# A change to a kernel

A Trainium2 kernel in Tile for eight cores. Each change is traced through the code before it is run; then its result is given, and at the end why.

## The kernel

This version passes the check below.

~~~python
import math
import numpy as np
import concourse.bass as bass
import concourse.tile as tile
from concourse import mybir
BF = mybir.dt.bfloat16
F32 = mybir.dt.float32
AF = mybir.ActivationFunctionType
OP = mybir.AluOpType
AX = mybir.AxisListType
S, E, H, DH, NT = 1024, 128, 8, 16, 8
NEX, FF = 8, 512
ISC = 1.0 / math.sqrt(128.0)
NPRE = 0
BOUND2 = 64.0 * 75.0 * 75.0
def input_shard_spec():
    return {"L0_attn_inputs": (("core_a", "core_b", "hbm"), None, None)}
def _consts():
    import ml_dtypes
    bf = ml_dtypes.bfloat16
    p = np.arange(128)
    h, c = p // 16, p % 16
    ident = np.eye(128)
    bd = (h[:, None] == h[None, :]).astype(float)
    P0 = np.zeros((128, 2, 128))
    P1 = np.zeros((128, 2, 128))
    P2 = np.zeros((128, 2, 128))
    for i in range(128):
        g, hl = divmod(h[i], 4)
        P0[i, g, 32 * hl + c[i]] = 1
        P1[i, g, 32 * hl + 16 + c[i]] = 1
        if c[i] % 2 == 1:
            P2[i, g, 32 * hl + 16 + c[i] - 1] = -1
        else:
            P2[i, g, 32 * hl + 16 + c[i] + 1] = 1
    selE = np.zeros((128, 4))
    for r in range(128):
        if r % 32 < 16:
            selE[r, r // 32] = 1
    M = (p[:, None] > p[None, :]).astype(float)
    emask = np.ones((128, 64))
    emask[127, 56:64] = 0
    Mp = np.eye(128)
    Mp[0, :] = -1
    Mp[:, 0] = 0
    oneh = np.zeros((128, 1024))
    for e in range(8):
        oneh[e, 128 * e:128 * e + 128] = 1
    sel8 = np.zeros((128, 8))
    sel8[p, h] = 1
    small = np.concatenate(
        [ident, bd, P1.reshape(128, 256), P2.reshape(128, 256),
         -P2.reshape(128, 256), P0.reshape(128, 256), M, selE, emask, Mp, oneh, sel8], axis=1)
    offs = {}
    o = 0
    for n, w in [("ident", 128), ("bd", 128), ("P1", 256), ("P2", 256), ("P2n", 256), ("P0", 256),
                 ("M", 128), ("selE", 4), ("emask", 64), ("Mp", 128), ("oneh", 1024), ("sel8", 8)]:
        offs[n] = (o, w)
        o += w
    div = np.exp(np.arange(0, E, 2, dtype=np.float32) * np.float32(-math.log(10000.0) / E)).astype(np.float64)
    w = div[p // 2]
    n = np.arange(1026)
    C = np.cos(w[:, None] * n)
    Sn = np.sin(w[:, None] * n)
    PE = np.where((p % 2 == 0)[:, None], Sn, C)[:, :1024]
    trig = np.stack([C[:, 1023::-1], Sn[:, 1023::-1], C[:, 1:1025], Sn[:, 1:1025], PE])
    return small.astype(bf), offs, trig.astype(bf), ident.astype(np.float32)
def kernel(tc, ins, outs):
    nc = tc.nc
    out = outs[0][:, :, :]
    I = {k.replace("L0_attn_", "a_").replace("L0_ffn_", "f_"): v[(slice(None),) * len(v.shape)] for k, v in ins.items()}
    V, A, G, T, SY = nc.vector, nc.scalar, nc.gpsimd, nc.tensor, nc.sync
    small_np, offs, trig_np, id32_np = _consts()
    small_d = nc.inline_tensor(small_np, name="csmall")
    trig_d = nc.inline_tensor(trig_np, name="ctrig")
    id32_d = nc.inline_tensor(id32_np, name="cid32")
    from contextlib import ExitStack
    with ExitStack() as ctx:
        pool = ctx.enter_context(tc.sbuf_pool(name="pers", bufs=1))
        ps = ctx.enter_context(tc.psum_pool(name="ps", bufs=1))
        def sc(shape, dt=F32):
            return ps.tile(shape, dt, name="sc", tag="sc", bufs=3)
        def acc(shape, dt=F32):
            return ps.tile(shape, dt, name="acc", tag="acc", bufs=1)
        def cxt(shape, dt=F32):
            return ps.tile(shape, dt, name="cx", tag="cx", bufs=1)
        def t_(shape, dt, name):
            return pool.tile(shape, dt, name=name, tag=name)
        work = ctx.enter_context(tc.sbuf_pool(name="work", bufs=1))
        eps = t_([128, 4], F32, "eps")
        G.memset(eps[:, 0:1], 1e-10)
        G.memset(eps[:, 1:2], 1e-6)
        G.memset(eps[:, 2:3], 1e-5)
        G.memset(eps[:, 3:4], 1.0)
        junk = t_([128, 8], F32, "junk")
        A.activation(out=junk[:, 0:1], in_=eps[:, 3:4], func=AF.Sqrt)
        x_sb = t_([128, NT, E], BF, "x_sb")
        xv = I["a_inputs"][0].rearrange("(h p t) e -> h p t e", h=2, p=128)
        for hf in range(2):
            SY.dma_start(out=x_sb[:, 4 * hf:4 * hf + 4], in_=xv[hf])
        cs = t_([128, small_np.shape[1]], BF, "cs")
        wrep = t_([128, 4, 16], BF, "wrep")
        A.dma_start(out=cs[:, 0:256], in_=small_d[:, 0:256])
        for i, k in enumerate(["Wq", "Wk", "Wv", "Wp"]):
            A.dma_start(out=wrep[:, i, :], in_=I["a_" + k].unsqueeze(0).broadcast_to([8, 16, 16]))
        cols = t_([128, 6], BF, "cols")
        for i, k in enumerate(["ln_gamma", "ln_beta"]):
            SY.dma_start(out=cols[:, i:i + 1], in_=I["a_" + k].unsqueeze(1))
        for i, k in enumerate(["u_bias", "v_bias"]):
            SY.dma_start(out=cols[:, 2 + i:3 + i], in_=I["a_" + k].rearrange("h d -> (h d)").unsqueeze(1))
        for i, k in enumerate(["bq", "bk"]):
            G.dma_start(out=cols[:, 4 + i:5 + i], in_=I["a_" + k].unsqueeze(1).unsqueeze(0).broadcast_to([8, 16, 1]))
        trigs = [work.tile([128, 1024], BF, name="trig%d" % i, tag="gg", bufs=4) for i in range(4)] + [t_([128, 1024], BF, "trig4")]
        SY.dma_start(out=trigs[4][:], in_=trig_d[4])
        SY.dma_start(out=cs[:, 256:], in_=small_d[:, 256:])
        for i in range(4):
            SY.dma_start(out=trigs[i][:], in_=trig_d[i])
        def con(n):
            o, w = offs[n]
            return cs[:, o:o + w]
        bvb = t_([128, 16], BF, "bvb")
        SY.dma_start(out=bvb[:], in_=I["a_bv"].partition_broadcast(128))
        bob = t_([128, 128], BF, "bob")
        SY.dma_start(out=bob[:], in_=I["a_bo"].partition_broadcast(128))
        wo = t_([128, 128], BF, "wo")
        SY.dma_start(out=wo[:], in_=I["a_Wo"][:, :])
        id32 = t_([128, 128], F32, "id32")
        SY.dma_start(out=id32[:], in_=id32_d[:, :])
        rb = t_([128, 3, 64], BF, "rb")
        for i, k in enumerate(["br1", "ln_scale", "ln_bias"]):
            SY.dma_start(out=rb[:, i, :], in_=I["f_" + k].partition_broadcast(128))
        br2b = t_([128, 8], BF, "br2b")
        SY.dma_start(out=br2b[:], in_=I["f_br2"].partition_broadcast(128))
        wr1 = t_([128, 64], BF, "wr1")
        SY.dma_start(out=wr1[:], in_=I["f_Wr1"][:, :])
        wr2b = t_([128, 8], BF, "wr2b")
        for i in range(2):
            SY.dma_start(out=wr2b[64 * i:64 * i + 64, :], in_=I["f_Wr2"][:, :])
        b2s = t_([8, 128], BF, "b2s")
        SY.dma_start(out=b2s[:], in_=I["f_b2"][:, :])
        big = pool.tile([128, 16384], BF, name="w1r", tag="big", bufs=1)
        w1 = big[:, 0:8192].rearrange("p (e f) -> p e f", e=NEX)
        SY.dma_start(out=w1, in_=I["f_W1"].rearrange("e d f -> d e f"))
        w1c = big[:, 8192:16384].rearrange("p (e f) -> p e f", e=NEX)
        SY.dma_start(out=w1c, in_=I["f_W1"][:, 0, :].partition_broadcast(128))
        w2 = t_([128, NEX, 4, 128], BF, "w2")
        SY.dma_start(out=w2[:], in_=I["f_W2"].rearrange("e (c f) d -> f e c d", f=128))
        ident = con("ident")
        bd3 = con("bd").rearrange("p (h d) -> p h d", h=8)
        wbd = t_([128, 4, 8, 16], BF, "wbd")
        wpad = t_([128, 2, 8, 32], BF, "wpad")
        G.memset(wpad[:], 0.0)
        def wexp(dst, i):
            G.tensor_tensor(out=dst, in0=bd3, in1=wrep[:, i, :].unsqueeze(1).broadcast_to([128, 8, 16]), op=OP.mult)
        wexp(wbd[:, 0], 0)
        wexp(wpad[:, 1, :, 0:16], 1)
        wexp(wbd[:, 3], 3)
        wexp(wpad[:, 0, :, 0:16], 0)
        wexp(wbd[:, 2], 2)
        def ln_stats(src, t0, t1, st, mv):
            for t in range(t0, t1):
                V.bn_stats(out=st[:, t, :], in_=src[:, t, :])
            for t in range(t0, t1):
                V.bn_aggr(out=mv[:, t, :], in_=st[:, t, :])
        st0 = t_([128, NT, 6], F32, "st0")
        mv0 = t_([128, NT, 2], F32, "mv0")
        r0 = t_([128, NT], F32, "r0")
        zq = work.tile([128, 2048], BF, name="zq", tag="gT", bufs=3)
        z = zq[:, 0:1024].rearrange("p (t e) -> p t e", t=NT)
        xnT = t_([128, 1032], BF, "xnT")
        colf = t_([128, 8], F32, "colf")
        colb = t_([128, 2], BF, "colb")
        G.memset(xnT[:, 1024:1032], 0.0)
        for hf in range(2):
            ts = slice(4 * hf, 4 * hf + 4)
            ln_stats(x_sb, 4 * hf, 4 * hf + 4, st0, mv0)
            A.activation(out=r0[:, ts], in_=mv0[:, ts, 1], func=AF.Sqrt, scale=1.0 + 1e-5, bias=eps[:, 0:1])
            V.reciprocal(out=r0[:, ts], in_=r0[:, ts])
            for t in range(4 * hf, 4 * hf + 4):
                V.tensor_scalar(out=z[:, t], in0=x_sb[:, t], scalar1=mv0[:, t, 0:1], scalar2=r0[:, t:t + 1], op0=OP.subtract, op1=OP.mult)
            if hf == 0:
                V.tensor_copy(out=colf[:, 0:6], in_=cols[:])
                V.tensor_tensor(out=colf[:, 6:7], in0=colf[:, 4:5], in1=colf[:, 3:4], op=OP.add)
                V.tensor_tensor(out=colb[:, 0:1], in0=colf[:, 4:5], in1=colf[:, 2:3], op=OP.add)
                V.tensor_copy(out=colb[:, 1:2], in_=colf[:, 5:6])
            zp = sc([128, 4, 128], BF)
            for t in range(4):
                T.transpose(zp[:, t], z[:, 4 * hf + t], ident)
            A.activation(out=xnT[:, 512 * hf:512 * hf + 512].rearrange("e (p t) -> e t p", t=4), in_=zp[:], func=AF.Identity,
                         scale=colf[:, 0:1], bias=colf[:, 1:2])
        A.activation(out=junk[:, 1:2], in_=r0[:, 7:8], func=AF.Exp)
        wpT_ps = sc([128, 128], BF)
        T.transpose(wpT_ps[:], wbd[:, 3].rearrange("p h d -> p (h d)"), ident)
        wpT = t_([128, 128], BF, "wpT")
        V.tensor_copy(out=wpT[:], in_=wpT_ps[:])
        qh = zq[:, 1024:2048]
        a = t_([128, 1032], BF, "a")
        G.memset(a[:, 1024:1032], 0.0)
        tCA = work.tile([128, 1032], BF, name="tCA", tag="pt", bufs=8)
        tSA = work.tile([128, 1032], BF, name="tSA", tag="pt", bufs=8)
        tCB = work.tile([128, 1032], BF, name="tCB", tag="pt", bufs=8)
        tSB = work.tile([128, 1032], BF, name="tSB", tag="pt", bufs=8)
        G.memset(tCB[:, 1024:1032], 0.0)
        G.memset(tSB[:, 1024:1032], 0.0)
        QA = t_([128, 2, 1024], BF, "QA")
        QB = t_([128, 2, 1024], BF, "QB")
        K = t_([128, 2, 1032], BF, "K")
        G.memset(K[:, :, 1024:1032], 0.0)
        pbias = t_([128, 2, 2], F32, "pbias")
        def P(n, g):
            return con(n)[:, 128 * g:128 * g + 128]
        def wg(i, g):
            return wpad[:, i, 4 * g:4 * g + 4].rearrange("p h d -> p (h d)")
        H2 = [slice(0, 512), slice(512, 1024)]
        for sl in H2:
            qp = sc([128, 512])
            T.matmul(qp[:], lhsT=wbd[:, 0].rearrange("p h d -> p (h d)"), rhs=xnT[:, sl], start=True, stop=True)
            A.activation(out=qh[:, sl], in_=qp[:], func=AF.Identity, bias=colf[:, 6:7])
            ap_ = sc([128, 512])
            T.matmul(ap_[:], lhsT=wpT[:], rhs=qh[:, sl], start=True, stop=True)
            A.activation(out=a[:, sl], in_=ap_[:], func=AF.Copy)
            V.tensor_tensor(out=tCA[:, sl], in0=a[:, sl], in1=trigs[0][:, sl], op=OP.mult)
            V.tensor_tensor(out=tSA[:, sl], in0=a[:, sl], in1=trigs[1][:, sl], op=OP.mult)
        pb_ps = sc([128, 2, 2])
        for g in range(2):
            T.matmul(pb_ps[:, g, :], lhsT=P("P0", g), rhs=colb[:], start=(g == 0), stop=True, skip_group_check=True)
        V.tensor_copy(out=pbias[:], in_=pb_ps[:])
        for sl in H2:
            V.tensor_tensor(out=tSB[:, sl], in0=a[:, sl], in1=trigs[3][:, sl], op=OP.mult)
            V.tensor_tensor(out=tCB[:, sl], in0=a[:, sl], in1=trigs[2][:, sl], op=OP.mult)
        def projK(g, hf, eng=None):
            sl = H2[hf]
            kp = (sc if eng is not None else acc)([128, 512])
            T.matmul(kp[:], lhsT=wg(1, g), rhs=xnT[:, sl], start=True, stop=False)
            T.matmul(kp[:], lhsT=P("P1", g), rhs=trigs[4][:, sl], start=False, stop=True)
            if eng is not A:
                V.tensor_scalar(out=K[:, g, sl], in0=kp[:], scalar1=pbias[:, g, 1:2], scalar2=None, op0=OP.add)
            else:
                A.activation(out=K[:, g, sl], in_=kp[:], func=AF.Identity, bias=pbias[:, g, 1:2])
        def projQ(g, A_, hf, eng=None):
            sl = H2[hf]
            qp = (sc if eng is not None else acc)([128, 512])
            rs = sl if A_ else slice(512 * hf + 1, 512 * hf + 513)
            T.matmul(qp[:], lhsT=wg(0, g), rhs=xnT[:, sl], start=True, stop=False)
            T.matmul(qp[:], lhsT=P("P1", g), rhs=(tCA if A_ else tCB)[:, rs], start=False, stop=False)
            T.matmul(qp[:], lhsT=P("P2" if A_ else "P2n", g), rhs=(tSA if A_ else tSB)[:, rs], start=False, stop=True)
            dst = (QA if A_ else QB)[:, g, sl]
            if eng is None:
                V.tensor_scalar(out=dst, in0=qp[:], scalar1=pbias[:, g, 0:1], scalar2=None, op0=OP.add)
            else:
                A.activation(out=dst, in_=qp[:], func=AF.Identity, bias=pbias[:, g, 0:1])
        for hf in range(2):
            projK(0, hf, V)
        for hf in range(2):
            projQ(0, False, hf, A)
        for hf in range(2):
            projQ(0, True, hf, A)
        Vt = t_([128, NT, 8, 32], BF, "Vt")
        Vs = t_([128, NT, 8, 16], BF, "Vs")
        G.memset(Vt[:], 0.0)
        G.memset(Vt[:, :, :, 16:17], 1.0)
        wv = wbd[:, 2].rearrange("p h d -> p (h d)")
        bv4 = bvb[:].unsqueeze(1).broadcast_to([128, 32, 16])
        def projV(s, hfs=(0, 1), al=None):
            for hf in hfs:
                vp = (al or acc)([128, 4, 128])
                for t in range(4):
                    if s == 0:
                        cl = xnT[:, 512 * hf + 128 * t:512 * hf + 128 * t + 128]
                    else:
                        cl = xnT[:, 512 * hf + t + 1:512 * hf + t + 510:4]
                    T.matmul(vp[:, t], lhsT=cl, rhs=wv, start=(t == 0), stop=True, skip_group_check=True)
                dst = Vt[:, 4 * hf:4 * hf + 4, :, 0:16] if s == 0 else Vs[:, 4 * hf:4 * hf + 4]
                V.tensor_tensor(out=dst.rearrange("p t h d -> p (t h) d"), in0=vp[:].rearrange("p t (h d) -> p (t h) d", h=8), in1=bv4, op=OP.add)
        projV(0, al=sc)
        prod = t_([128, 2, 1024], BF, "prod")
        Es = t_([128, NT, 8], F32, "Es")
        xbo = t_([128, NT, 128], F32, "xbo")
        x2 = t_([128, NT, 128], F32, "x2")
        Mi = t_([128, 128], mybir.dt.int16, "Mi")
        V.tensor_copy(out=Mi[:], in_=con("M"))
        Mb = Mi[:].unsqueeze(1).broadcast_to([128, 8, 128])
        sdp = {}
        G.tensor_tensor(out=xbo[:], in0=x_sb[:], in1=bob[:].unsqueeze(1).broadcast_to([128, NT, 128]), op=OP.add)
        def sd_prod(g):
            V.tensor_tensor(out=prod[:, g], in0=QA[:, g], in1=K[:, g, 1:1025], op=OP.mult)
        def sd_mm():
            ep = acc([128, NT, 8])
            sdp[0] = ep
            for t in range(NT):
                o = 512 * (t // 4) + t % 4
                for g in range(2):
                    T.matmul(ep[:, t, 4 * g:4 * g + 4], lhsT=prod[:, g, o:o + 509:4], rhs=con("selE"), start=(t == 0 and g == 0), stop=True, skip_group_check=True)
            A.activation(out=Es[:], in_=ep[:], func=AF.Exp, scale=ISC)
        def sd_mask():
            V.tensor_tensor(out=Es[:], in0=Es[:], in1=con("emask").rearrange("p (t h) -> p t h", t=NT), op=OP.mult)
        sqt = {}
        sqs = {}
        nrm = t_([128, 4], F32, "nrm")
        nr1 = t_([1, 4], F32, "nr1")
        flag = t_([1, 1], mybir.dt.int32, "flag")
        def bound_sq(i):
            src = [a[:, 0:1024], QA[:, 0], QA[:, 1], K[:, 0, 0:1024], K[:, 1, 0:1024]][i]
            if i // 2 not in sqt:
                sqt[i // 2] = work.tile([128, 2048], BF, name="sq", tag="gT", bufs=3)
            sqs[i] = sqt[i // 2][:, 1024 * (i % 2):1024 * (i % 2) + 1024]
            V.tensor_tensor(out=sqs[i], in0=src, in1=src, op=OP.mult)
        bps = {}
        def bound_mm():
            bp = acc([128, 3, 8, 8])
            for t in range(NT):
                for i in range(5):
                    o = ((i + 1) // 2, 4 * ((i + 1) % 2)) if i else (0, 0)
                    w = 4 if i else 8
                    T.matmul(bp[:, o[0], t, o[1]:o[1] + w], lhsT=sqs[i][:, 128 * t:128 * t + 128], rhs=con("selE") if i else con("sel8"),
                             start=(t == 0 and i == 0), stop=True, skip_group_check=True)
            V.tensor_reduce(out=nrm[:, 0:3], in_=bp[:].rearrange("p i t h -> p i (t h)"), op=OP.max, axis=AX.X)
        def bound_fin():
            np_ = acc([1, 3, 128])
            for i in range(3):
                T.transpose(np_[:, i], nrm[:, i:i + 1], id32[:])
            V.tensor_reduce(out=nr1[:, 0:3], in_=np_[:], op=OP.max, axis=AX.X)
            V.tensor_tensor(out=nr1[:, 1:2], in0=nr1[:, 1:2], in1=nr1[:, 2:3], op=OP.mult)
            V.scalar_tensor_tensor(out=nr1[:, 3:4], in0=nr1[:, 0:1], scalar=8.0, in1=nr1[:, 1:2], op0=OP.mult, op1=OP.add)
            V.tensor_scalar(out=flag[:], in0=nr1[:, 3:4], scalar1=BOUND2, scalar2=None, op0=OP.is_le)
        w1p = t_([128, NEX, 2 * FF], BF, "w1p")
        def prep_w1(e, j):
            sl_ = slice(512 * j, 512 * j + 512)
            G.tensor_tensor(out=w1p[:, e, sl_], in0=w1[:, e, sl_], in1=w1c[:, e, sl_], op=OP.subtract)
            if j == 1:
                SY.dma_start(out=w1p[0:1, e], in_=I["f_b1"][e:e + 1, :])
        def segs_of(qf, kt):
            d = kt - 4 * qf
            if 0 <= d < 4:
                sg = []
                if d > 0:
                    sg.append((QB, 0, 0, 128 * d))
                if d < 3:
                    sg.append((QA, 128 * d, 128 * (d + 1), 512 - 128 * (d + 1)))
                return sg, 384
            return [(QA if d < 0 else QB, 0, 0, 512)], 512
        pts = {}
        def score_mm(qf, g, kt, prs):
            q0 = 512 * qf
            segs, n = segs_of(qf, kt)
            sps = {pr: sc([128, 2, 512]) for pr in prs}
            for si, (Qx, po, qo, w) in enumerate(segs):
                for pr in prs:
                    for j in range(2):
                        rr = slice(64 * pr + 32 * j, 64 * pr + 32 * j + 32)
                        T.matmul(sps[pr][:, j, po:po + w], lhsT=K[rr, g, 128 * kt:128 * kt + 128], rhs=Qx[rr, g, q0 + qo:q0 + qo + w],
                                 start=(si == 0), stop=True, skip_group_check=True)
            return sps
        def score_exp(qf, g, kt, pr, sp):
            n = segs_of(qf, kt)[1]
            pt_ = work.tile([128, 1032], BF, name="pt", tag="pt", bufs=8)
            pt = pt_[:, 0:1024].rearrange("p (j q) -> p j q", j=2)
            A.activation(out=pt[:, :, 0:n], in_=sp[:, :, 0:n], func=AF.Exp, scale=ISC)
            qc = 128 * kt - 1 - 512 * qf
            if 0 <= qc < 512:
                G.memset(pt[0:1, :, qc:qc + 1], 0.0)
            pts[qf, g, kt, 2 * pr] = pt[:, 0]
            pts[qf, g, kt, 2 * pr + 1] = pt[:, 1]
        def diag_mm(qf, g, pr):
            q0 = 512 * qf
            sb_ = sc([128, 2, 512])
            sa_ = sc([128, 2, 512])
            for tl, Qx in ((sb_, QB), (sa_, QA)):
                for t in range(4):
                    for j in range(2):
                        rr = slice(64 * pr + 32 * j, 64 * pr + 32 * j + 32)
                        tt = slice(q0 + 128 * t, q0 + 128 * t + 128)
                        T.matmul(tl[:, j, 128 * t:128 * t + 128], lhsT=K[rr, g, tt], rhs=Qx[rr, g, tt], start=(t == 0), stop=True, skip_group_check=True)
            V.copy_predicated(out=sa_[:].rearrange("p j (t q) -> p (j t) q", t=4), mask=Mb, data=sb_[:].rearrange("p j (t q) -> p (j t) q", t=4))
            return sa_
        def diag_exp(qf, g, pr, sa_):
            pt = work.tile([128, 8, 128], BF, name="ptd", tag="ptd", bufs=4)
            A.activation(out=pt[:].rearrange("p a q -> p (a q)"), in_=sa_[:].rearrange("p j q -> p (j q)"), func=AF.Exp, scale=ISC)
            G.affine_select(out=pt[:], in_=pt[:], pattern=[[0, 8], [-1, 128]], compare_op=OP.not_equal, fill=0.0, base=-1, channel_multiplier=1)
            for j in range(2):
                pts[qf, g, "d", 2 * pr + j] = pt[:, 4 * j:4 * j + 4].rearrange("p t q -> p (t q)")
        cxs = {}
        cTs = {}
        def pv(qf, g, u, first, last):
            if first:
                cxs[qf, g] = cxt([128, 512])
            cx = cxs[qf, g]
            if u == "d":
                sgl = [(4 * qf + t, 128 * t, 128 * t, 128) for t in range(4)]
            else:
                sgl = [(u, po, qo, w) for (_, po, qo, w) in segs_of(qf, u)[0]]
            for si, (kt, po, qo, w) in enumerate(sgl):
                for hl in range(4):
                    T.matmul(cx[32 * hl:32 * hl + 32, qo:qo + w], lhsT=Vt[:, kt, 4 * g + hl, :], rhs=pts[qf, g, u, hl][:, po:po + w],
                             start=(first and si == 0), stop=last, skip_group_check=True)
            if last:
                if g == 0:
                    cTs[qf] = work.tile([128, 2, 512], BF, name="cT", tag="cT", bufs=2)
                V.tensor_copy(out=cTs[qf][:, g], in_=cx[:])
        cnT = [t_([128, 4, 128], BF, "cnT%d" % i) for i in range(2)]
        def post_a(qf):
            for _ in post_ag(qf):
                pass
        def post_ag(qf):
            cT = cTs[qf]
            ts = slice(4 * qf, 4 * qf + 4)
            ev = work.tile([128, 4, 8, 16], F32, name="ev", tag="ev", bufs=2)
            G.tensor_tensor(out=ev[:].rearrange("p t h d -> p (t h) d"), in0=Vs[:, ts].rearrange("p t h d -> p (t h) d"),
                            in1=Es[:, ts].rearrange("p t h -> p (t h)").unsqueeze(2).broadcast_to([128, 32, 16]), op=OP.mult)
            ctp = acc([128, 4, 8, 32], BF)
            for t in range(4):
                for g in range(2):
                    T.transpose(ctp[:, t, 4 * g:4 * g + 4].rearrange("p h d -> p (h d)"), cT[:, g, t:t + 509:4], ident)
            den = work.tile([128, 4, 8], F32, name="den", tag="den", bufs=2)
            V.tensor_tensor(out=den[:], in0=ctp[:, :, :, 16], in1=Es[:, ts], op=OP.add)
            V.reciprocal(out=den[:], in_=den[:])
            yield
            V.tensor_tensor(out=ev[:].rearrange("p t h d -> p (t h) d"), in0=ctp[:, :, :, 0:16].rearrange("p t h d -> p (t h) d"),
                            in1=ev[:].rearrange("p t h d -> p (t h) d"), op=OP.add)
            cn = work.tile([128, 4, 128], BF, name="cn", tag="cn", bufs=2)
            V.tensor_tensor(out=cn[:].rearrange("p t (h d) -> p (t h) d", h=8), in0=ev[:].rearrange("p t h d -> p (t h) d"),
                            in1=den[:].rearrange("p t h -> p (t h)").unsqueeze(2).broadcast_to([128, 32, 16]), op=OP.mult)
            yield
            cnp = acc([128, 4, 128], BF)
            for t in range(4):
                T.transpose(cnp[:, t], cn[:, t], ident)
            V.tensor_copy(out=cnT[qf][:], in_=cnp[:])
        mhalf = t_([128, 64], F32, "mhalf")
        G.memset(mhalf[:], -0.5)
        wr1f = t_([128, 64], F32, "wr1f")
        V.tensor_copy(out=wr1f[:], in_=wr1[:])
        wr2 = t_([128, 2, 8], F32, "wr2")
        G.memset(wr2[:], 0.0)
        for i in range(2):
            V.tensor_scalar(out=wr2[64 * i:64 * i + 64, i], in0=wr2b[64 * i:64 * i + 64, :], scalar1=0.5, scalar2=None, op0=OP.mult)
        zT1 = [t_([128, 512], BF, "zT1_%d" % i) for i in range(2)]
        wTs = [t_([8, 512], BF, "wTs_%d" % i) for i in range(2)]
        R = {}
        def rt(n, shape, dt=F32):
            return work.tile(shape, dt, name=n, tag=n, bufs=1)
        def rsqrt4(dst, src, e):
            V.tensor_scalar(out=dst, in0=src, scalar1=e, scalar2=None, op0=OP.add)
            G.tensor_tensor(out=dst, in0=dst, in1=mhalf[:, 0:4], op=OP.pow)
        def post_b(hf):
            ts = slice(4 * hf, 4 * hf + 4)
            op_ = acc([128, 4, 128])
            for t in range(4):
                T.matmul(op_[:, t], lhsT=cnT[hf][:, t], rhs=wo[:], start=(t == 0), stop=True, skip_group_check=True)
            V.tensor_tensor(out=x2[:, ts], in0=op_[:], in1=xbo[:, ts], op=OP.add)
        def rbb(i):
            return rb[:, i, :].unsqueeze(1).broadcast_to([128, 4, 64])
        def router(hf):
            for _ in router_g(hf):
                pass
        def router_g(hf):
            st2, mv2, r2 = rt("st2", [128, 4, 6]), rt("mv2", [128, 4, 2]), rt("r2", [128, 4])
            z2 = rt("z2", [128, 4, 128])
            xh = x2[:, 4 * hf:4 * hf + 4]
            ln_stats(xh, 0, 4, st2, mv2)
            rsqrt4(r2[:], mv2[:, :, 1], 1e-5)
            yield
            for t in range(4):
                V.tensor_scalar(out=z2[:, t], in0=xh[:, t], scalar1=mv2[:, t, 0:1], scalar2=r2[:, t:t + 1], op0=OP.subtract, op1=OP.mult)
            yield
            zp = acc([128, 4, 128])
            for t in range(4):
                T.transpose(zp[:, t], z2[:, t], id32[:])
            zf = rt("zf", [128, 4, 128])
            V.tensor_copy(out=zf[:], in_=zp[:])
            V.tensor_copy(out=zT1[hf][:], in_=zf[:].rearrange("p a b -> p (a b)"))
            G.memset(zT1[hf][0:1, :], 1.0)
            yield
            hp = acc([128, 4, 64])
            for t in range(4):
                T.matmul(hp[:, t], lhsT=zf[:, t], rhs=wr1f[:], start=(t == 0), stop=True, skip_group_check=True)
            hs = rt("hs", [128, 4, 64])
            V.tensor_tensor(out=hs[:], in0=hp[:], in1=rbb(0), op=OP.add)
            st3, mv3, r3 = rt("st3", [128, 4, 6]), rt("mv3", [128, 4, 2]), rt("r3", [128, 4])
            ln_stats(hs, 0, 4, st3, mv3)
            rsqrt4(r3[:], mv3[:, :, 1], 1e-6)
            yield
            for t in range(4):
                V.tensor_scalar(out=hs[:, t], in0=hs[:, t], scalar1=mv3[:, t, 0:1], scalar2=r3[:, t:t + 1], op0=OP.subtract, op1=OP.mult)
            V.tensor_tensor(out=hs[:], in0=hs[:], in1=rbb(1), op=OP.mult)
            V.tensor_tensor(out=hs[:], in0=hs[:], in1=rbb(2), op=OP.add)
            h3 = rt("h3", [128, 4, 64])
            V.tensor_tensor(out=h3[:], in0=hs[:], in1=hs[:], op=OP.mult)
            V.tensor_scalar(out=h3[:], in0=h3[:], scalar1=0.7978845608028654 * 0.044715, scalar2=0.7978845608028654, op0=OP.mult, op1=OP.add)
            V.tensor_tensor(out=h3[:], in0=h3[:], in1=hs[:], op=OP.mult)
            yield
            A.activation(out=h3[:], in_=h3[:], func=AF.Tanh)
            yield
            V.scalar_tensor_tensor(out=hs[:], in0=h3[:], scalar=1.0, in1=hs[:], op0=OP.add, op1=OP.mult)
            yield
            gp = acc([128, 2, 128])
            for t in range(2):
                T.transpose(gp[:, t], hs[:, 2 * t:2 * t + 2].rearrange("p a b -> p (a b)"), id32[:])
            gTr = rt("gTr", [128, 2, 128])
            V.tensor_copy(out=gTr[:], in_=gp[:])
            yield
            lp = acc([128, 4, 8])
            for t in range(2):
                T.matmul(lp[:, 2 * t:2 * t + 2], lhsT=gTr[:, t], rhs=wr2[:], start=(t == 0), stop=True, skip_group_check=True)
            lg, top = rt("lg", [128, 4, 8]), rt("top", [128, 4, 8])
            V.tensor_tensor(out=lg[:], in0=lp[:], in1=br2b[:].unsqueeze(1).broadcast_to([128, 4, 8]), op=OP.add)
            for t in range(4):
                V.max(out=top[:, t], in_=lg[:, t])
            dm = rt("dm", [128, 4, 2])
            V.tensor_tensor(out=dm[:, :, 0], in0=top[:, :, 0], in1=top[:, :, 1], op=OP.subtract)
            yield
            A.activation(out=dm[:, :, 0], in_=dm[:, :, 0], func=AF.Tanh, scale=0.5)
            yield
            V.tensor_scalar(out=dm[:, :, 1], in0=dm[:, :, 0], scalar1=-0.5, scalar2=0.5, op0=OP.mult, op1=OP.add)
            V.tensor_scalar(out=dm[:, :, 0], in0=dm[:, :, 0], scalar1=0.5, scalar2=0.5, op0=OP.mult, op1=OP.add)
            m1, m2 = rt("m1", [128, 4, 8]), rt("m2", [128, 4, 8])
            for m, k in ((m1, 0), (m2, 1)):
                V.tensor_tensor(out=m[:], in0=lg[:], in1=top[:, :, k:k + 1].broadcast_to([128, 4, 8]), op=OP.is_equal)
                V.tensor_tensor(out=m[:], in0=m[:], in1=dm[:, :, k:k + 1].broadcast_to([128, 4, 8]), op=OP.mult)
            V.tensor_tensor(out=m1[:], in0=m1[:], in1=m2[:], op=OP.add)
            yield
            wp_ = acc([8, 4, 128])
            for t in range(4):
                T.transpose(wp_[:, t], m1[:, t], id32[:])
            V.tensor_copy(out=wTs[hf][:], in_=wp_[:].rearrange("p a b -> p (a b)"))
        ze = {}
        def gate(hf, e):
            bp = acc([128, 512])
            T.matmul(bp[:], lhsT=con("oneh")[0:8, 128 * e:128 * e + 128], rhs=wTs[hf][:], start=True, stop=True)
            z = work.tile([128, 512], BF, name="ze", tag="ze", bufs=3)
            V.tensor_tensor(out=z[:], in0=bp[:], in1=zT1[hf][:], op=OP.mult)
            ze[hf, e] = z
        hxt = pool.tile([128, 16384], BF, name="hx", tag="big", bufs=1)
        hx = hxt[:, 0:4096 * max(NPRE, 1)].rearrange("p (e j c q) -> p e j c q", e=max(NPRE, 1), j=2, c=4)
        def pre(e, j, c):
            if j == 0 and (0, e) not in ze:
                gate(0, e)
            xp = acc([128, 512])
            T.matmul(xp[:], lhsT=w1p[:, e, 512 * j + 128 * c:512 * j + 128 * c + 128], rhs=(zT1[0] if j else ze[0, e])[:], start=True, stop=True)
            V.tensor_copy(out=hx[:, e, j, c], in_=xp[:])
        def keep_busy(w=512):
            dp = acc([128, 512])
            T.matmul(dp[:, 0:w], lhsT=ident, rhs=cs[:, 0:w], start=True, stop=True)
        ys = {}
        def second(hf, e, gT, cs_):
            yp = ys[hf]
            for t in range(4):
                for c in cs_:
                    T.matmul(yp[:, t], lhsT=gT[:, c, 128 * t:128 * t + 128], rhs=w2[:, e, c], start=False, stop=(e == NEX - 1 and c == 3), skip_group_check=True)
        def begin(hf):
            ys[hf] = cxt([128, 4, 128])
            for t in range(4):
                T.matmul(ys[hf][:, t], lhsT=wTs[hf][:, 128 * t:128 * t + 128], rhs=b2s[:], start=(t == 0), stop=False, skip_group_check=True)
        def gtile():
            return work.tile([128, 2048], BF, name="gT", tag="gT", bufs=3)[:].rearrange("p (c q) -> p c q", c=4)
        def expert_pre(e):
            gT = gtile()
            for cc in range(2):
                gg = work.tile([128, 1024], BF, name="gg", tag="gg", bufs=4)[:].rearrange("p (c q) -> p c q", c=2)
                A.activation(out=gg, in_=hx[:, e, 1, 2 * cc:2 * cc + 2], func=AF.Gelu_apprx_tanh)
                V.tensor_tensor(out=gT[:, 2 * cc:2 * cc + 2], in0=gg, in1=hx[:, e, 0, 2 * cc:2 * cc + 2], op=OP.mult)
            second(0, e, gT, range(4))
        def expert(hf, e):
            if (hf, e) not in ze:
                gate(hf, e)
            gT = gtile()
            for cc in range(2):
                xg = sc([128, 2, 512])
                for j in range(2):
                    c = 2 * cc + j
                    T.matmul(xg[:, j], lhsT=w1p[:, e, 512 + 128 * c:640 + 128 * c], rhs=zT1[hf][:], start=True, stop=True)
                gg = work.tile([128, 1024], BF, name="gg", tag="gg", bufs=4)[:].rearrange("p (c q) -> p c q", c=2)
                A.activation(out=gg, in_=xg[:], func=AF.Gelu_apprx_tanh)
                xl = sc([128, 2, 512])
                for j in range(2):
                    c = 2 * cc + j
                    T.matmul(xl[:, j], lhsT=w1p[:, e, 128 * c:128 * c + 128], rhs=ze[hf, e][:], start=True, stop=True)
                V.tensor_tensor(out=gT[:, 2 * cc:2 * cc + 2], in0=xl[:], in1=gg, op=OP.mult)
            return gT
        mine = t_([128, NT * 128], BF, "mine")
        every = [t_([128, 8, 512], BF, "every")] * 2
        def finish(hf):
            sl = slice(512 * hf, 512 * hf + 512)
            V.tensor_tensor(out=mine[:, sl].rearrange("p (t e) -> p t e", t=4), in0=ys[hf][:], in1=x2[:, 4 * hf:4 * hf + 4], op=OP.add)
            with tc.collective(replica_groups=[list(range(8))], shared_outs=[every[hf][:]], sems=1) as cc:
                (recv,) = cc.sems
                cc.remote_dma_broadcast_einops(every[hf][:], mine[:, sl], remote_sem=recv, repeat="R p f -> S p R f")
                cc.wait_inc(recv, 16, acquire=[every[hf][:]])
            SY.dma_start(out=out.rearrange("r (h p t) e -> h p r (t e)", h=2, p=128)[hf], in_=every[hf][:])
        units = []
        for qf in range(2):
            for g in range(2):
                kts = [4, 5, 6, 7, 0, 1, 2, 3] if qf == 0 else [0, 1, 2, 3, 4, 5, 6, 7]
                for i, kt in enumerate(kts):
                    units.append((qf, g, kt, i))
        with tc.manual_schedule():
            half0 = []
            for f, args in [(projK, ()), (projQ, (False,)), (projQ, (True,))]:
                for hf in range(2):
                    half0.append((f, (1,) + args + (hf,)))
            w1l = [(prep_w1, (i // 2, i % 2)) for i in range(16)]
            half0 = dict(enumerate(half0))
            half0.update({6: (projV, (1, (0,))), 7: (projV, (1, (1,))), 9: (sd_mm, ()), 12: (bound_mm, ()), 14: (bound_fin, ())})
            dve0 = {0: (bound_sq, (0,)), 1: (bound_sq, (1,)), 2: (sd_prod, (0,)), 3: (bound_sq, (3,)),
                    7: (sd_prod, (1,)), 8: (bound_sq, (2,)), 9: (bound_sq, (4,)), 10: (sd_mask, ())}
            pre_l = [(e, 1, c) for e in range(NPRE) for c in range(4)] + [(e, 0, c) for e in range(NPRE) for c in range(4)]
            def stage0():
                yield from post_ag(0)
                yield
                post_b(0)
                yield from router_g(0)
            chain = None
            zready = wready = False
            steps = 0
            pend = []
            dlast = None
            for n, (qf, g, kt, i) in enumerate(units):
                if dlast is None:
                    sps = score_mm(qf, g, kt, (0, 1))
                    for pr in range(2):
                        score_exp(qf, g, kt, pr, sps[pr])
                else:
                    sp0 = score_mm(qf, g, kt, (0,))[0]
                    score_exp(qf, g, kt, 0, sp0)
                    diag_exp(*dlast)
                    dlast = None
                    sp1 = score_mm(qf, g, kt, (1,))[1]
                    score_exp(qf, g, kt, 1, sp1)
                while len(pend) > 1:
                    pv(*pend.pop(0))
                pend.append((qf, g, kt, i == 0, False))
                if i == 7:
                    pend.insert(len(pend) - 1, (qf, g, "d", False, False))
                    pend[-1] = (qf, g, kt, False, True)
                if n == 17:
                    chain = stage0()
                if chain is not None and next(chain, "end") == "end":
                    chain = None
                    wready = True
                if 4 <= n and w1l:
                    f, args = w1l.pop(0)
                    f(*args)
                for d in (half0, dve0):
                    if n in d:
                        f, args = d.pop(n)
                        f(*args)
                if n >= 23:
                    for _ in range(-(-len(pre_l) // (32 - n))):
                        if pre_l and (pre_l[0][1] == 1 or wready):
                            pre(*pre_l.pop(0))
                if i in (1, 4):
                    dlast = (qf, g, i // 3, diag_mm(qf, g, i // 3))
            while pend:
                pv(*pend.pop(0))
            for a_ in pre_l:
                pre(*a_)
            if chain is not None:
                for _ in chain:
                    pass
            assert not half0
        post_a(1)
        rv = nc.values_load(flag[0:1, 0:1], min_val=0, max_val=1)
        with tc.If(rv < 1):
            MM = hxt[:, 0:2048].bitcast(mybir.dt.int16)
            DD = hxt[:, 2048:4096].bitcast(mybir.dt.int16)
            G.memset(MM, 1)
            G.memset(DD, 0)
            G.affine_select(out=MM, in_=MM, pattern=[[1, 2048]], compare_op=OP.is_gt, fill=0, base=-1024, channel_multiplier=-1)
            G.affine_select(out=DD, in_=DD, pattern=[[1, 2048]], compare_op=OP.not_equal, fill=1, base=-1025, channel_multiplier=-1)
            cnn = hxt[:, 4096:5120].rearrange("p (t e) -> p t e", t=NT)
            for qt in range(NT):
                qs = slice(128 * qt, 128 * qt + 128)
                ms = slice(1024 - 128 * qt, 2048 - 128 * qt)
                cc8 = work.tile([128, 8], F32, name="cc8", tag="cc8", bufs=2)
                cp = acc([128, 8])
                for g in range(2):
                    T.matmul(cp[:, 4 * g:4 * g + 4], lhsT=prod[:, g, qs], rhs=con("selE"), start=(g == 0), stop=True, skip_group_check=True)
                V.tensor_copy(out=cc8[:], in_=cp[:])
                for h in range(H):
                    g, hl = divmod(h, 4)
                    rr = slice(32 * hl, 32 * hl + 32)
                    sA, sB = sc([128, 1024]), sc([128, 1024])
                    for tl, Qx in ((sA, QA), (sB, QB)):
                        for sl in H2:
                            T.matmul(tl[:, sl], lhsT=Qx[rr, g, qs], rhs=K[rr, g, sl], start=True, stop=True)
                    sS = work.tile([128, 2048], BF, name="sS", tag="gT", bufs=3)[:].bitcast(F32)
                    V.tensor_copy(out=sS, in_=sA[:])
                    V.copy_predicated(out=sS, mask=MM[:, ms], data=sB[:])
                    V.copy_predicated(out=sS, mask=DD[:, ms], data=cc8[:, h:h + 1].broadcast_to([128, 1024]))
                    mx = work.tile([128, 2], F32, name="mx", tag="mx", bufs=2)
                    V.tensor_reduce(out=mx[:, 0:1], in_=sS, op=OP.max, axis=AX.X)
                    V.tensor_scalar(out=mx[:, 0:1], in0=mx[:, 0:1], scalar1=-ISC, scalar2=None, op0=OP.mult)
                    pb = hxt[:, 5120:6144]
                    A.activation(out=pb, in_=sS, func=AF.Exp, scale=ISC, bias=mx[:, 0:1], accum_out=mx[:, 1:2])
                    V.reciprocal(out=mx[:, 1:2], in_=mx[:, 1:2])
                    pp = acc([128, 8, 128], BF)
                    for kt in range(8):
                        T.transpose(pp[:, kt], pb[:, 128 * kt:128 * kt + 128], ident)
                    pT = hxt[:, 6144:7168].rearrange("p (k q) -> p k q", k=8)
                    V.tensor_copy(out=pT, in_=pp[:])
                    co = acc([128, 16])
                    for kt in range(8):
                        T.matmul(co[:], lhsT=pT[:, kt], rhs=Vt[:, kt, h, 0:16], start=(kt == 0), stop=(kt == 7))
                    V.tensor_scalar(out=cnn[:, qt, 16 * h:16 * h + 16], in0=co[:], scalar1=mx[:, 1:2], scalar2=None, op0=OP.mult)
            for hf in range(2):
                cp2 = acc([128, 512], BF)
                for t in range(4):
                    T.transpose(cp2[:, 128 * t:128 * t + 128], cnn[:, 4 * hf + t], ident)
                V.tensor_copy(out=cnT[hf][:], in_=cp2[:].rearrange("e (p t) -> e t p", t=4))
            post_b(0)
            router(0)
            for e in range(NPRE):
                ze.pop((0, e))
                for r in range(8):
                    pre(e, r // 4, r % 4)
        A.activation(out=junk[0:1, 3:4], in_=cnT[1][0:1, 0, 0:1], func=AF.Gelu_apprx_tanh)
        post_b(1)
        begin(0)
        for e in range(NPRE):
            expert_pre(e)
            if e == 0:
                router(1)
        prev = None
        todo = [(0, e) for e in range(NPRE, NEX)] + [(1, e) for e in range(NEX)]
        if NPRE == 0:
            router(1)
        for hf, e in todo:
            gT = expert(hf, e)
            if prev is not None:
                second(*prev, range(4))
                if prev[1] == NEX - 1:
                    finish(prev[0])
                    begin(1)
            prev = (hf, e, gT)
        second(*prev, range(4))
        finish(1)
~~~

## The check

Each version is built for the chip and then run in the instruction-level simulator with its race detector on. The run must end, and the outputs must be finite and agree with the reference within bounds. A version can fail by a data race, a semaphore race, a deadlock, NaN or inf, wrong values, a read of memory that it has not written, or a refusal by the build. The simulator fills memory that was never written with NaN and refuses most reads of bytes that still belong to an earlier tile. Tile gives a tile its slot at its first write; tiles of one tag take their slots in the order in which the code first writes them, while other ready work may be reordered; a deadlock over slots is found when the kernel is built.

## Change 1, to the kernel above

~~~diff
--- before.py
+++ after.py
@@ -398,15 +398,20 @@
                     cTs[qf] = work.tile([128, 2, 512], BF, name="cT", tag="cT", bufs=2)
                 V.tensor_copy(out=cTs[qf][:, g], in_=cx[:])
         cnT = [t_([128, 4, 128], BF, "cnT%d" % i) for i in range(2)]
+        evs = {}
+        def sd_ev(qf):
+            ts = slice(4 * qf, 4 * qf + 4)
+            ev = work.tile([128, 4, 8, 16], F32, name="ev", tag="ev", bufs=2)
+            G.tensor_tensor(out=ev[:].rearrange("p t h d -> p (t h) d"), in0=Vs[:, ts].rearrange("p t h d -> p (t h) d"),
+                            in1=Es[:, ts].rearrange("p t h -> p (t h)").unsqueeze(2).broadcast_to([128, 32, 16]), op=OP.mult)
+            evs[qf] = ev
         def post_a(qf):
             for _ in post_ag(qf):
                 pass
         def post_ag(qf):
             cT = cTs[qf]
             ts = slice(4 * qf, 4 * qf + 4)
-            ev = work.tile([128, 4, 8, 16], F32, name="ev", tag="ev", bufs=2)
-            G.tensor_tensor(out=ev[:].rearrange("p t h d -> p (t h) d"), in0=Vs[:, ts].rearrange("p t h d -> p (t h) d"),
-                            in1=Es[:, ts].rearrange("p t h -> p (t h)").unsqueeze(2).broadcast_to([128, 32, 16]), op=OP.mult)
+            ev = evs[qf]
             ctp = acc([128, 4, 8, 32], BF)
             for t in range(4):
                 for g in range(2):
@@ -414,7 +419,6 @@
             den = work.tile([128, 4, 8], F32, name="den", tag="den", bufs=2)
             V.tensor_tensor(out=den[:], in0=ctp[:, :, :, 16], in1=Es[:, ts], op=OP.add)
             V.reciprocal(out=den[:], in_=den[:])
-            yield
             V.tensor_tensor(out=ev[:].rearrange("p t h d -> p (t h) d"), in0=ctp[:, :, :, 0:16].rearrange("p t h d -> p (t h) d"),
                             in1=ev[:].rearrange("p t h d -> p (t h) d"), op=OP.add)
             cn = work.tile([128, 4, 128], BF, name="cn", tag="cn", bufs=2)
@@ -524,7 +528,7 @@
             V.tensor_copy(out=wTs[hf][:], in_=wp_[:].rearrange("p a b -> p (a b)"))
         ze = {}
         def gate(hf, e):
-            bp = acc([128, 512])
+            bp = sc([128, 512])
             T.matmul(bp[:], lhsT=con("oneh")[0:8, 128 * e:128 * e + 128], rhs=wTs[hf][:], start=True, stop=True)
             z = work.tile([128, 512], BF, name="ze", tag="ze", bufs=3)
             V.tensor_tensor(out=z[:], in0=bp[:], in1=zT1[hf][:], op=OP.mult)
@@ -601,7 +605,7 @@
             half0 = dict(enumerate(half0))
             half0.update({6: (projV, (1, (0,))), 7: (projV, (1, (1,))), 9: (sd_mm, ()), 12: (bound_mm, ()), 14: (bound_fin, ())})
             dve0 = {0: (bound_sq, (0,)), 1: (bound_sq, (1,)), 2: (sd_prod, (0,)), 3: (bound_sq, (3,)),
-                    7: (sd_prod, (1,)), 8: (bound_sq, (2,)), 9: (bound_sq, (4,)), 10: (sd_mask, ())}
+                    7: (sd_prod, (1,)), 8: (bound_sq, (2,)), 9: (bound_sq, (4,)), 10: (sd_mask, ()), 13: (sd_ev, (0,)), 20: (sd_ev, (1,))}
             pre_l = [(e, 1, c) for e in range(NPRE) for c in range(4)] + [(e, 0, c) for e in range(NPRE) for c in range(4)]
             def stage0():
                 yield from post_ag(0)
@@ -657,7 +661,6 @@
                 for _ in chain:
                     pass
             assert not half0
-        post_a(1)
         rv = nc.values_load(flag[0:1, 0:1], min_val=0, max_val=1)
         with tc.If(rv < 1):
             MM = hxt[:, 0:2048].bitcast(mybir.dt.int16)
@@ -666,7 +669,10 @@
             G.memset(DD, 0)
             G.affine_select(out=MM, in_=MM, pattern=[[1, 2048]], compare_op=OP.is_gt, fill=0, base=-1024, channel_multiplier=-1)
             G.affine_select(out=DD, in_=DD, pattern=[[1, 2048]], compare_op=OP.not_equal, fill=1, base=-1025, channel_multiplier=-1)
-            cnn = hxt[:, 4096:5120].rearrange("p (t e) -> p t e", t=NT)
+            cnn = hxt[:, 4096:4352].rearrange("p (h d) -> p h d", h=8)
+            G.memset(cnn, 0.0)
+            G.memset(cnn[:, :, 16:17], 1.0)
+            G.memset(Es[:], 0.0)
             for qt in range(NT):
                 qs = slice(128 * qt, 128 * qt + 128)
                 ms = slice(1024 - 128 * qt, 2048 - 128 * qt)
@@ -700,31 +706,42 @@
                     co = acc([128, 16])
                     for kt in range(8):
                         T.matmul(co[:], lhsT=pT[:, kt], rhs=Vt[:, kt, h, 0:16], start=(kt == 0), stop=(kt == 7))
-                    V.tensor_scalar(out=cnn[:, qt, 16 * h:16 * h + 16], in0=co[:], scalar1=mx[:, 1:2], scalar2=None, op0=OP.mult)
-            for hf in range(2):
-                cp2 = acc([128, 512], BF)
-                for t in range(4):
-                    T.transpose(cp2[:, 128 * t:128 * t + 128], cnn[:, 4 * hf + t], ident)
-                V.tensor_copy(out=cnT[hf][:], in_=cp2[:].rearrange("e (p t) -> e t p", t=4))
+                    V.tensor_scalar(out=cnn[:, h, 0:16], in0=co[:], scalar1=mx[:, 1:2], scalar2=None, op0=OP.mult)
+                cp2 = acc([128, 2, 128], BF)
+                for g in range(2):
+                    T.transpose(cp2[:, g], cnn[:, 4 * g:4 * g + 4].rearrange("p h d -> p (h d)"), ident)
+                V.tensor_copy(out=cTs[qt // 4][:, :, 128 * (qt % 4):128 * (qt % 4) + 128], in_=cp2[:])
+            sd_ev(0)
+            sd_ev(1)
+            post_a(0)
             post_b(0)
             router(0)
             for e in range(NPRE):
                 ze.pop((0, e))
                 for r in range(8):
                     pre(e, r // 4, r % 4)
-        A.activation(out=junk[0:1, 3:4], in_=cnT[1][0:1, 0, 0:1], func=AF.Gelu_apprx_tanh)
-        post_b(1)
+        A.activation(out=junk[0:1, 3:4], in_=cTs[1][0:1, 0, 0:1], func=AF.Gelu_apprx_tanh)
+        def stage1():
+            yield from post_ag(1)
+            yield
+            post_b(1)
+            yield from router_g(1)
+        chain = stage1()
         begin(0)
         for e in range(NPRE):
             expert_pre(e)
-            if e == 0:
-                router(1)
+            for _ in range(3):
+                next(chain, None)
         prev = None
         todo = [(0, e) for e in range(NPRE, NEX)] + [(1, e) for e in range(NEX)]
-        if NPRE == 0:
-            router(1)
         for hf, e in todo:
+            if hf == 1 and e == 0:
+                for _ in chain:
+                    pass
             gT = expert(hf, e)
+            if hf == 0:
+                for _ in range(2):
+                    next(chain, None)
             if prev is not None:
                 second(*prev, range(4))
                 if prev[1] == NEX - 1:
~~~

### Trace

1. Hunks in order.
 - `evs`/`sd_ev(qf)`: new function that allocates tag `ev` (bufs=2, [128,4,8,16] F32, 2048 B per partition), writes it on Pool from `Vs` and `Es`, and stores the tile in `evs[qf]`.
 - `post_ag`: the `ev` write is gone, replaced by `ev = evs[qf]`; one `yield` is gone.
 - `gate`: its PSUM tile moves from tag `acc` to tag `sc`.
 - `dve0`: `sd_ev(0)` at n=13, `sd_ev(1)` at n=20.
 - `post_a(1)` before the If is gone.
 - If body: `cnn` becomes `hxt[:, 4096:4352]` as [128,8,32]; memsets of `cnn` and `Es`; per-qt transposes into `cTs`; then `sd_ev(0)`, `sd_ev(1)`, `post_a(0)`.
 - Tail: the junk activation reads `cTs[1]`; the `stage1` generator is stepped twice per hf=0 expert and drained before (1,0).

2. `gate` on `sc`. The largest `sc` tile is [128,2,512] F32 = 4096 B = 2 banks, so 3 bufs use 6 banks, plus one `acc` and one `cx`: 8 banks. A [128,512] F32 tile fits. For each expert the first writes run bp, xg, xl, xg, xl; each is consumed by V or A before a fourth is needed. bp is read only by the `ze` multiply, which waits on `zT1[hf]` and `wTs[hf]`. For hf=0 both exist already; for hf=1 the drain supplies them. No slot cycle appears.

3. `sd_ev(0)` at n=13: who writes its inputs? `Vs[:, 0:4]` comes from `projV(1,(0,))` at n=6. `Es` comes from `sd_mm` at n=9 and `sd_mask` at n=10. At n=20, `Vs[:, 4:8]` was written at n=7. The chain begins at n=17 and reads `evs[0]`, after n=13. The ordering between Pool and V follows from tile accesses, so these two calls are sound.

4. Removed yield. In `post_ag(0)` the first step now does transposes, den, ev and cn. `ctp` ([128,4,8,32] BF = 2048 B, one bank) is released by V after the ev add; the next `acc` is `cnp` or whatever the loop issues between. V's reads of `ctp` are now complete in the step that opened it, which shortens its life. Stage0 has 2 yields outside the router (one in post_ag, one bare) and 11 in `router_g`: 13, so the 14th next ends it. From n=17 that is n=30, inside the 32 units.

5. If body layout. `cTs` columns are queries in sequence order: the xnT evacuation writes `(p t)`, and post_ag reads `cT[:, g, t:t + 509:4]`. `cnn` [128 q, 8 heads, 32] has the context in 0:16 and 1.0 at 16; four heads make 128 columns, whose transpose puts head hl at partition 32*hl, matching `pv`. `Es` = 0 gives den = 1 and ev = 0. cnn takes elements 4096..4351, clear of pb at 5120 and DD, which ends at 4095. `cp2` [128,2,128] BF is 512 B. The numbers agree when the branch is taken.

6. Which tiles cross the If? `cTs[1]`, `Es`, `cnT`, `x2`, `zT1`, `wTs` are allocated before it and rewritten in place, so either path leaves valid data under the same tile. Does `evs` follow this? `sd_ev` does not rewrite in place: its body runs `ev = work.tile(...)` and `evs[qf] = ev`. Python traces the If body whatever the runtime flag is, so after the trace `evs[1]` names a fourth tile of tag `ev`, whose first write is the Pool multiply inside `with tc.If(rv < 1)`.

7. Who reads that tile? `post_a(1)` no longer stands before the If. The sole reader of half 1 is `stage1`, traced after the If: `post_ag(1)` takes `ev = evs[1]` and V does `in1=ev[:]` in the add with `ctp`. So the read outside the branch names the tile that, before this read, is written only inside.

8. Is the branch taken? `flag` is the is_le result against `BOUND2`, so rv = 1 when the bound holds and the body is skipped. BOUND2 = 64·5625 = 360000 guards the exponent range; the body is the safe softmax fallback. The drawn float32 inputs are not printed, but pre-normalised activations with ordinary weights lie well under it, so the skip is the expected path.

9. What lies under the read on the skipped path? Tiles of tag `ev`: E0 (n=13), E1 (n=20), E0' and E1' (in the If). Two slots. E0 is last read in the chain step at n=17; E1 now has no reader at all, so its release depends only on its own write. E0' and E1' must reuse those slots. If the slots alternate, E0=0, E1=1, E0'=0, E1'=1, and E1' lies on bytes that physically hold the right product, written by E1. If they do not, E1' may lie instead on a slot with other contents. The printed lines do not fix which.

10. Does the alternating case save it? The bytes still belong to E1: the write that would hand them to E1' was jumped over, and the simulator refuses most reads of bytes that belong to an earlier tile. With the other slot choice the bytes are never written (NaN) or another tile's. Dependency tracking does not help, since it orders the read after the branch but creates no write on the skipped path. The finding follows: a stale-tile read at the first V add of `stage1`.

11. Remaining tail. `begin(0)` opens `cx` after the last copy into `cTs[1]`. Stage1 also has 13 yields, so 14 nexts, against 2·8 = 16 calls in hf=0; the drain at (1,0) adds nothing. `den` and `cn` of half 1 are allocated and written outside the If, and so are all `rt` tiles of router(1). `junk` reads partition 0 of `cTs[1]`, written by `pv`. `finish(0)` follows second(0,7), after x2 half 0. These close.

12. Weighing. The one fault is `evs[1]` rebound inside the conditional and read after it. It is met on every run that skips the fallback, before any output of half 1. Should the simulator track only values, the alternating slot case would give correct numbers, which leaves some chance of a pass; a wrong slot would give wrong values. The forecast is a refused read of bytes still owned by the earlier `ev` tile.

Verdict before the run: it reads memory that it has not written, or goes out of bounds (chance of passing: 23 in 100).

### Result

The version read memory that it had not written, or went out of bounds.

~~~text
concourse.bass_interp.WorkerFailure: Worker process crashed during simulation: 1 (exit code 1), 2 (exit code 1), 3 (exit code 1), 4 (exit code 1), 5 (exit code 1), 6 (exit code 1), 7 (exit code 1), 8 (exit code 1)
Worker 1 raised RuntimeError: Attempt to read data for sbuf tensor ev_3735 (id: 304) accessed memory that's potentially conflicting with
- ev_1012 (line 404, id: 128)
(The other workers' errors are in this exception's `raised`, and on stderr.)
~~~

## Trying a fix

Steps 6 to 10 found it. The read tile ev_3735 (id 304) is the binding made by `sd_ev(1)` in the skipped arm; ev_1012 (id 128), from line 404, is likely an `ev` tile of the calls at n=13 and n=20. One repair is to keep the earlier tile.

~~~diff
--- before.py
+++ after.py
@@ -402,5 +402,5 @@
         def sd_ev(qf):
             ts = slice(4 * qf, 4 * qf + 4)
-            ev = work.tile([128, 4, 8, 16], F32, name="ev", tag="ev", bufs=2)
+            ev = evs[qf] if qf in evs else work.tile([128, 4, 8, 16], F32, name="ev", tag="ev", bufs=2)
             G.tensor_tensor(out=ev[:].rearrange("p t h d -> p (t h) d"), in0=Vs[:, ts].rearrange("p t h d -> p (t h) d"),
                             in1=Es[:, ts].rearrange("p t h -> p (t h)").unsqueeze(2).broadcast_to([128, 32, 16]), op=OP.mult)
~~~

The arm now rewrites the two tiles made at n=13 and n=20, so the read in `stage1` has a writer on either path. Two `ev` tiles sit in two slots and neither is displaced, so no slot wait or space is added. `den`, `cn` and the router tiles of the arm are read only there. What remains is a second fault hidden behind the first, in the interleaving of `stage1` with the experts on `acc` and `sc`; every such tile is consumed within its step. Chance of passing: 90 in 100.

The patched version passed the check.

The pass bears out the rebinding as the fault. The patch cures it: each half keeps the tile written at n=13 or n=20, and the arm would overwrite that tile in place. It gives up no part of the change, and the check asks for no other mend. If the arm was skipped, as step 8 expects, the pass proves nothing of the numbers it computes; the patched version was not run on a chip.

## Why change 1 failed

Rule, from the message and the statement of the check: most reads of bytes that still belong to an earlier tile are refused, and a write that a skipped branch jumps over hands nothing over.

In the first kernel `post_ag` wrote and read its own `ev`, with `post_a(1)` before the If.

The chip is unclear for the failing version: if the older tile is the n=20 one, its bytes hold the right product; if it is the n=13 one, half 1 gets half 0's data.

The trace in hindsight. Steps 6, 7 and 10 decided it.

Step 2 is false in "for hf=1 the drain supplies them": 14 next calls end the chain and hf=0 makes 16, two per expert, so it ends in (0,6) and the drain is empty, as step 11 itself counts.

Step 6 is false for half 1 in "rewritten in place, so either path leaves valid data": `cnT[1]`, `x2` half 1, `zT1[1]` and `wTs[1]` are first written by `stage1`, after the If. This is harmless, since their readers come later.

Step 10 is false in "at the first V add of `stage1`": the first V add there is `V.tensor_tensor(out=den[:], in0=ctp[:, :, :, 16], in1=Es[:, ts], op=OP.add)`, which reads no `ev`. The add with `in1=ev[:]` comes after it and the reciprocal. The finding does not change.

Step 8, the skipped branch, rested on unprinted inputs; the message fits it. The result settles step 10's doubt, a refusal rather than NaN, but not step 9's slot. In the patched version that question is gone, since only two `ev` tiles are made.

To carry over. When a tile allocation moves into a helper that is also called inside a runtime `If`, check which tile the Python name holds after the body is traced. A reader after the `If` needs a tile that is written on the skipped path too.
